# A change to a kernel

A Trainium2 kernel in raw Bass. Each change is traced through the code before it is run; then its result is given, and at the end why.

## The inputs

From the reference program:

~~~python
kernel_name = 'mk_decoder_preln_d1_seqx_r2_042e71'
~~~

The reference program's inputs, by name, type and shape:

~~~text
x: float32 [2, 2048, 512]
ctx_1024: float32 [2, 77, 512]
mask_BxS2_bk0: bool [2, 77]
L0_attn_Wq: float32 [512, 512]
L0_attn_bq: float32 [512]
L0_attn_Wk: float32 [512, 512]
L0_attn_bk: float32 [512]
L0_attn_Wv: float32 [512, 512]
L0_attn_bv: float32 [512]
L0_xattn_Wq: float32 [512, 32]
L0_xattn_bq: float32 [32]
L0_xattn_Wk: float32 [512, 32]
L0_xattn_bk: float32 [32]
L0_xattn_Wv: float32 [512, 32]
L0_xattn_bv: float32 [32]
L0_xattn_Wout: float32 [512, 512]
L0_xattn_bout: float32 [512]
L0_ffn_Wg: float32 [8, 512]
L0_ffn_W1: float32 [8, 512, 2048]
L0_ffn_W2: float32 [8, 1024, 512]
~~~

## The kernel

This version passes the check below. Parts that the changes do not touch are left out, as marked.

~~~python
from contextlib import ExitStack
import concourse.bass as bass
from concourse import mybir
F32 = mybir.dt.float32
F32R = mybir.dt.float32r
BF16 = mybir.dt.bfloat16
U32 = mybir.dt.uint32
I32 = mybir.dt.int32
U8 = mybir.dt.uint8
ALU = mybir.AluOpType
ACT = mybir.ActivationFunctionType
AX = mybir.AxisListType
P = 128
D = 512
KC = D // P
NB, S = 2, 2048
N = NB * S
GT = 512
NG = S // GT
TI = GT // P
# ... lines 21 to 24 left out
CK, XH = 77, 32
PADW = 96
EX, TOPK, INNER = 8, 2, 1024
CAP = int(N * TOPK * 1.25 / EX)
ET = CAP // P
# ... lines 30 to 32 left out
STG = 4
CHUNKS = [4, 4, 2]
GROUPS = NB * NG
# ... lines 36 to 47 left out
SOON, SOON_TILES = GROUPS - 2, 2
SOON_SLOTS = SOON_TILES * P
# ... lines 50 to 52 left out
TABLE = TRASH + N * TOPK
# ... lines 54 to 56 left out
def late_until(g, place):
    return sum(len(jobs) for at, jobs in LATE_AT.items() if at <= (g, place))
def decoder(nc, x, wq, wk, wv, bq, bk, bv, ctxT, xwqT, xbq, xwk, xbk, xwv4, xbv4, wout, bout,
            mask, wg, w1, w2, out):
    x3d = nc.dram_tensor("x3_rows", (N + P, D), F32, kind="Internal").ap()
    table = nc.dram_tensor("slot_table", (TABLE, 2), U32, kind="Internal").ap()
    spill = nc.dram_tensor("late_xT", (2, 2, P, KC * GT), F32, kind="Internal").ap()
# ... lines 64 to 72 left out
    def keep(name, shape, dt=F32):
        return place(name, shape, dt, keep_at)
# ... lines 75 to 91 left out
    tok = keep("tok", [P, TI, TOPK])
    toki = keep("toki", [P, TI, TOPK], I32)
    trash = keep("trash", [P, TI, TOPK])
    trashi = keep("trashi", [P, TI, TOPK], I32)
# ... lines 96 to 112 left out
    topi = keep("topi", [P, TI, EX], U32)
    gd_raw = keep("gd_raw", [P, TI])
    gd = keep("gd", [P, TI])
    ge = keep("ge", [P, TI])
    gs = keep("gs", [P, TI])
    gate = keep("gate", [P, TI, TOPK])
    ef = keep("ef", [P, TI, TOPK])
    oh = keep("oh", [P, TI, TOPK, EX])
    hot = keep("hot", [P, TI, EX], BF16)
    pos = keep("pos", [P, TI, EX])
    ohp = keep("ohp", [P, TI, TOPK, EX])
# ... lines 124 to 134 stand in the diff
    need_i = keep("need_i", [1, EX])
    zero8 = keep("zero8", [1, EX])
    metaf = keep("metaf", [1, 4, EX + 1])
    meta = keep("meta", [1, 4, EX + 1], U32)
    offs = keep("offs", [P, TI, TOPK])
    efs = keep("efs", [P, TI, TOPK])
    unused = keep("unused", [P, 1])
    used_soon = keep("used_soon", [P, 1])
    etab_soon = keep("etab_soon", [P, SOON_TILES, 2], U32)
    etab_next = keep("etab_next", [P, ET, 2], U32)
    etab = keep("etab", [P, len(CHUNKS) * TI, 2], U32)
    tabinit = keep("tabinit", [P, (EX + 1) * ET + SOON_TILES, 2], I32)
# ... lines 147 to 152 left out
    for q in range(2):
        slot_at.append(front_at[0])
        xT.append((fr(f"xT{q}_hi", [P, KC, GT], F32R), fr(f"xT{q}_lo", [P, KC, GT], F32R)))
    q_at = front_at[0]
    qT = [fr(f"qT{g}", [P, KC, GT]) for g in range(EARLY)]
# ... lines 158 to 174 left out
    zrow = fr("zrow", [P, D])
# ... lines 176 to 182 left out
    def alias(name, shape, dt, at):
        return place(name, shape, dt, [at])
# ... lines 185 to 187 left out
    xT2 = alias("xT2", [P, KC, GT], F32, one_at + 8192 * 6)
# ... lines 189 to 218 left out
    stage = [ff(f"stage{i}", [P, 1024]) for i in range(STG)]
    w2_hi = ff("w2_hi", [P, FJ, D], F32R)
    w2_lo = ff("w2_lo", [P, FJ, D], F32R)
    hg_hi = ff("hg_hi", [P, FJ, GT], F32R)
    hg_lo = ff("hg_lo", [P, FJ, GT], F32R)
    xe_hi = ff("xe_hi", [P, KC, GT], F32R)
    xe_lo = ff("xe_lo", [P, KC, GT], F32R)
    xg = ff("xg", [P, TI, D])
    gl = [ff(f"gl{i}", [P, GT]) for i in range(2)]
    hp = [ff(f"hp{i}", [P, GT]) for i in range(2)]
    ost = [ff(f"ost{i}", [P, D]) for i in range(4)]
    assert base + ffn_at[0] <= nc.sbuf_usable_end, ffn_at
    with ExitStack() as ctx:
        pg = ctx.enter_context(nc.psum_tensor("pg", [P, 4, 512], F32))
        pt = [ctx.enter_context(nc.psum_tensor(f"pt{i}", [P, 512], F32)) for i in range(2)]
        pj = [ctx.enter_context(nc.psum_tensor(f"pj{i}", [P, 512], F32)) for i in range(2)]
        def sem(name):
            return ctx.enter_context(nc.semaphore(name))
# ... lines 237 to 301 left out
        s_x2t = sem("x2_tile_ready")
        s_neg3 = sem("x2_means_ready")
        s_rstd3 = sem("x2_rstd_ready")
        s_xn3 = sem("xn3_ready")
        s_lg = sem("logits_ready")
        s_gd = sem("gate_diff_ready")
        s_ge = sem("gate_exp_ready")
        s_hot = sem("onehot_ready")
# ... lines 310 to 318 stand in the diff
        s_wst = [sem(f"w_piece_loaded{i}") for i in range(STG)]
# ... lines 320 to 325 stand in the diff
        s_xet = sem("xe_psum_ready")
        s_xehi = sem("xe_hi_ready")
        s_xelo = sem("xe_lo_ready")
        s_h = sem("h_psum_ready")
        s_gl = sem("gelu_ready")
        s_hp = sem("gelu_gate_ready")
        s_hghi = sem("hg_hi_ready")
        s_hglo = sem("hg_lo_ready")
        s_y = sem("expert_out_psum_ready")
        s_yev = sem("expert_out_scaled")
        s_add = sem("rows_added")
# ... lines 337 to 343 stand in the diff
        def wait_alone(engine, semaphore, value):
            if not isinstance(value, int):
                engine.to_reg(value)
            engine.wait_ge(s_const, 2)
            engine.wait_ge(semaphore, value)
        def rows_ready(engine, s):
            if s:
                engine.wait_ge(s_xn, s)
# ... lines 352 to 354 left out
        def _(sp):
# ... lines 356 to 376 left out
            sp.dma_start(table_t, tabinit[:].bitcast(U32)).then_inc(s_init, 16)
# ... lines 378 to 398 left out
            def dst(s):
                t = stage[s % STG]
                return t[:] if s < W1P else t[:].rearrange("p (f n) -> p f n", f=2)
            def first_pieces(pieces):
                for s in pieces:
                    if s >= STG:
                        sp.wait_ge(s_w_lo, s - STG + 1)
                    sp.dma_start(dst(s), piece(0, s)).then_inc(s_wst[s % STG], 16)
            for g in range(GROUPS):
                if g == GROUPS - 2:
# ... lines 409 to 415 stand in the diff
                if g == SOON:
                    first_pieces(range(STG, STG + 2))
                if g == GROUPS - 1:
                    first_pieces(range(STG + 2, STG + 6))
                for q in range(2):
                    if g == RELOAD_AT[q]:
                        sp.wait_ge(s_proj, JA + (q + 1) * KC)
                        sp.wait_ge(s_spill, 64)
                        for half in range(2):
                            sp.dma_start(xT[q][half][:].bitcast(F32).rearrange("p k t -> p (k t)"), spill[q, half]
                                         ).then_inc(s_reload[q], 16)
                sp.wait_ge(s_xn3, (g + 1) * TI)
                sp.dma_start(x3_g[g], xn3[:]).then_inc(s_x3, 16)
                if g + 4 < GROUPS:
# ... lines 430 to 441 stand in the diff
                        sp.wait_ge(s_etc, e)
                        sp.dma_start(etab_next[:], table_t[:, bass.ds(e * ET + SOON_TILES, ET)]).then_inc(s_etab, 16)
                    sp.wait_ge(s_w_lo, e * WP + s - STG + 1)
                    if s < W1P:
                        src = w1[bass.ds(e, 1), s].rearrange("o p n -> (o p) n")
                    else:
                        src = w2[bass.ds(e, 1)].rearrange("o (q f p) n -> (o q) p f n",
                                                          q=W2P, p=P)[s - W1P]
                    sp.dma_start(dst(s), src).then_inc(s_wst[s % STG], 16)
            sp.wait_ge(s_etc, EX)
            sp.dma_start(etab_next[:], table_t[:, EX * ET + SOON_TILES:(EX + 1) * ET + SOON_TILES]).then_inc(s_etab, 16)
            tiles = sp.value_load(meta[0:1, 1, EX:EX + 1], min_val=0, max_val=EX * ET + SOON_TILES)
            wait_alone(sp, s_add, 16 + 16 * tiles)
        @block.gpsimd
        def _(pool):
# ... lines 457 to 462 left out
            def inverse_std(q):
                step(p.tensor_scalar(var_e[q][:], mv[q][:, :, 1], LN_EPS, None, ALU.add))
                return p.tensor_tensor(rstd[q][:], var_e[q][:], half_neg[:], ALU.pow)
            def inverse_std_of(q, squares):
                step(p.tensor_scalar(var_e[q][:], squares[:], 1.0 / D, LN_EPS, ALU.mult, ALU.add))
                return p.tensor_tensor(rstd[q][:], var_e[q][:], half_neg[:], ALU.pow)
            def rstd_in(s):
# ... lines 470 to 474 left out
                p.tensor_scalar(neg_mean[0][:], mv[0][:, :, 0], -1.0, None, ALU.mult)
                step(inverse_std(0))
                p.tensor_tensor(shift[0][:], neg_mean[0][:], rstd[0][:], ALU.mult).then_inc(s_rstd, 1)
# ... lines 478 to 481 left out
            p.memset(zrow[:], 0.0)
# ... lines 483 to 485 left out
            step(p.iota(tabinit[:, :, 0], pattern=[[0, (EX + 1) * ET + SOON_TILES]], base=N, channel_multiplier=1))
# ... lines 487 to 496 left out
            p.memset(metaf[:, 1, 0:1], float(SOON_TILES))
            p.memset(metaf[:, 2, 0:1], 1.0)
            p.iota(iota8i[:], pattern=[[1, EX]], base=0, channel_multiplier=0)
            p.iota(toki[:], pattern=[[P, TI], [0, TOPK]], base=0, channel_multiplier=1)
            p.iota(trashi[:], pattern=[[TOPK * P, TI], [P, TOPK]], base=TRASH,
                   channel_multiplier=1).then_inc(s_const, 1)
            pool.wait_ge(s_const, 2)
            p.dma_start(out[N:N + P, :], zrow[:]).then_inc(s_add, 16)
            def k_sums(s, tiles):
                for i in tiles:
# ... lines 507 to 511 left out
                    else:
                        pool.wait_ge(s_ks, s * TI + i)
                        ins = p.tensor_tensor(k_sum[:], k_sum[:], kf[i % 2][:], ALU.add)
                    ins.then_inc(s_ks, 1)
            for s in range(GROUPS):
                if s == 0:
                    k_sums(s, range(2))
                if s + 1 < GROUPS:
                    rstd_in(s + 1)
# ... lines 521 to 527 stand in the diff
                    if s == 0:
                        pool.wait_ge(s_o, TI)
                    p.tensor_tensor(qT[s // KC][:, s % KC, :], fe[s % 2][:], frl[s % 2][:],
                                    ALU.add).then_inc(s_fmq, 1)
            def rstd_1(g):
                pool.wait_ge(s_sq, max(8 * g, TI))
                inverse_std_of(0, sq1).then_inc(s_rstd1, 1)
            def sigma(g):
                pool.wait_ge(s_s2, g + 1)
                step(p.tensor_scalar(sig[:, 0], mv2[:, :, 1], CK / (CK - 1.0), None, ALU.mult))
                p.tensor_tensor(sig[:, 1], sig[:, 0], half_pos[:], ALU.pow).then_inc(s_sig, 1)
            def norm3(g):
                pool.wait_ge(s_sq, min(8 * g + 12, 8 * GROUPS))
                if g:
                    pool.wait_ge(s_xn3, g * TI)
                step(inverse_std_of(1, sq3))
                p.tensor_tensor(shift[1][:], neg3[:], rstd[1][:], ALU.mult).then_inc(s_rstd3, 1)
# ... lines 545 to 555 stand in the diff
                for i in range(SOON_TILES):
                    p.indirect_dma_start(
                        out=xg[:, i, :], out_offset=None, in_=x3d,
                        in_offset=bass.IndirectOffsetOnAxis(ap=etab_soon[:, i, 0:1], axis=0)).then_inc(s_xg, 16)
            def add_soon():
                for i in range(SOON_TILES):
                    pool.wait_ge(s_yev, i + 2)
                    pool.wait_ge(s_add, 16 + 16 * i)
# ... lines 564 to 579 stand in the diff
            for g in range(GROUPS):
                if g >= 1:
                    scatter(g - 1, range(0, TI * TOPK // 2 - 1))
                    late_q(late(g - 1, 1))
                    scatter(g - 1, range(TI * TOPK // 2 - 1, TI * TOPK - 2))
                late_q(late(g - 1, 2))
                if g + 1 < GROUPS:
                    if g >= 1:
                        scatter(g - 1, range(TI * TOPK - 2, TI * TOPK))
                    rstd_1(g + 1)
# ... lines 590 to 602 stand in the diff
                        out=xg[:, i, :], out_offset=None, in_=x3d,
# ... lines 604 to 622 stand in the diff
                tb_next = pool.value_load(meta[0:1, 1, bass.ds(e + 1, 1)], min_val=SOON_TILES, max_val=EX * ET + SOON_TILES)
                wait_alone(pool, s_add, 16 + 16 * tb)
                p.tensor_copy(etab[:, 0:ET], etab_next[:]).then_inc(s_etc, 1)
                wait_alone(pool, s_etc, e + 1)
# ... lines 627 to 633 stand in the diff
                def add_rows(c):
                    for i in range(CHUNKS[c]):
                        t = 4 * c + i
                        wait_alone(pool, s_yev, tb + t + 2)
                        wait_alone(pool, s_add, 16 + 16 * (tb + t))
                        p.indirect_dma_start(
                            out=out, out_offset=bass.IndirectOffsetOnAxis(ap=etab[:, t, 0:1], axis=0),
                            in_=ost[i][:], in_offset=None, compute_op=ALU.add).then_inc(s_add, 16)
                with pool.If(count > 4 * P):
                    ahead(0, CHUNKS[1], False)
                    add_rows(0)
                    with pool.If(count > 8 * P):
                        ahead(1, CHUNKS[2], False)
                        add_rows(1)
                        ahead(2, CHUNKS[0], True)
                        add_rows(2)
                    with pool.Else():
                        ahead(1, CHUNKS[0], True)
                        add_rows(1)
                with pool.Else():
                    ahead(0, CHUNKS[0], True)
# ... lines 655 to 657 left out
        def _(act):
# ... lines 659 to 735 left out
            def turned_rows(to, tiles, bank):
                for i in tiles:
                    turned(to[:, :, i * P:(i + 1) * P], (bank + i) % 2)
            def late_q(jobs):
                for s in jobs:
# ... lines 741 to 745 left out
                    i, c = s % 2, slice(s % KC, s % KC + 1)
# ... lines 747 to 753 left out
            def squares(g, pair, means, negative, to):
                act.wait_ge(means, 2 * g + pair + 1)
                for i in range(2 * pair, 2 * pair + 2):
# ... lines 757 to 760 left out
                    a.activation(junk[i % 2][:], xr[g % 4][:, i, :], ACT.Square, bias=negative[:, i:i + 1],
                                 accum_out=to[:, i:i + 1]).then_inc(s_sq, 1)
# ... lines 763 to 780 left out
            def gate_exp(g):
                act.wait_ge(s_gd, g + 1)
                a.activation(ge[:], gd[:], ACT.Exp).then_inc(s_ge, 1)
# ... lines 784 to 786 left out
            def split(e, s):
                act.wait_ge(s_wst[s % STG], e * (16 * WP // STG) + 16 * (s // STG + 1))
                a.activation(w_dst(s), stage[s % STG][:], ACT.Copy).then_inc(s_w_hi, 1)
# ... lines 790 to 802 left out
            for g in range(GROUPS):
# ... lines 804 to 809 left out
                    turned_rows(xT2, range(2), 1)
                    late_q(late(g, 0))
                    squares_1(g + 1, 1)
                    turned_rows(xT2, range(2, TI), 1)
                if g == GROUPS - 1:
                    rows_hi(0, range(SOON_TILES))
                    for s in range(2, STG):
                        split(0, s)
                squares_3(g)
# ... lines 819 to 826 stand in the diff
                if j < FJ:
                    act.wait_ge(s_h, j + 1)
                    if j >= 2:
                        act.wait_ge(s_hp, j - 1)
                    a.activation(gl[j % 2][:, 0:SOON_SLOTS], pg[:, j % 2, 0:SOON_SLOTS], ACT.Gelu).then_inc(s_gl, 1)
                if j >= 1:
                    act.wait_ge(s_hp, j)
                    a.activation(soon_hi[:, j - 1, :], hp[(j - 1) % 2][:, 0:SOON_SLOTS], ACT.Copy).then_inc(s_hghi, 1)
                if j == 0:
                    split(0, STG)
                if j == 1:
                    split(0, STG + 1)
                    split(0, STG + 2)
                if j == 2:
                    normalise3(GROUPS - 1)
                if j == 3:
                    split(0, STG + 3)
                if j == 4:
# ... lines 845 to 851 stand in the diff
                rows_hi(SOON_TILES, range(2 * i, 2 * i + 2))
            act.wait_ge(s_meta, 1)
            with act.Fori(0, EX) as e:
                count = act.value_load(meta[0:1, 0, bass.ds(e, 1)], min_val=0, max_val=CAP)
                tb = act.value_load(meta[0:1, 1, bass.ds(e, 1)], min_val=SOON_TILES, max_val=EX * ET + SOON_TILES)
                ib = act.value_load(meta[0:1, 2, bass.ds(e, 1)], min_val=1, max_val=EX * 3 + 1)
                three_chunks = act.value_load(meta[0:1, 3, bass.ds(e, 1)], min_val=0, max_val=1)
                with act.Fori(0, len(CHUNKS)) as c:
                    left = act.snap(count - c * (4 * P), min_val=-8 * P, max_val=CAP)
                    first = act.snap(tb + c * 4, min_val=SOON_TILES, max_val=EX * ET + 10)
                    next_is_full = act.snap(three_chunks * (c % 2) < 1, min_val=0, max_val=1)
                    following = act.snap(first + 2 + (c < 2) * 2, min_val=2, max_val=EX * ET + 14)
# ... lines 864 to 866 left out
                    def out_scaled(i):
# ... lines 868 to 871 left out
                        a.activation(ost[i][:], pj[i % 2][:], ACT.Copy,
                                     scale=etab[:, bass.ds(c * 4 + i, 1), 1:2].rearrange("p o w -> p (o w)").bitcast(F32)
# ... lines 874 to 879 left out
                    with act.If(left > 0):
                        for j in range(FJ + 1):
# ... lines 882 to 891 left out
                            if j < 2:
                                with act.If(own_weights > 0):
                                    act.wait_ge(s_y, first + 1)
                                    for s in range(W1P + 2 * j, W1P + 2 * j + 2):
                                        split(e, s)
                            if j >= 1:
                                with act.If(weights_next > 0):
                                    split(e + 1, j - 1)
# ... lines 900 to 908 left out
        def _(pe):
# ... lines 910 to 950 left out
            def xattn_scores():
                pe.wait_ge(s_xev, 1)
                for m in range(KC):
                    to = pt[1][:, m * NB * CK:(m + 1) * NB * CK] if m < 3 else pt[0][:, 0:NB * CK]
                    mm(to, xwqT_sb[:, m * P:(m + 1) * P], kT[:], start=True, stop=True)
# ... lines 956 to 977 left out
            def project(s):
                x_hi, x_lo = xT[s % 2]
                for j in range(JOBS[s]):
# ... lines 981 to 1002 left out
                    if j < TI:
                        tk = slice(j * P, (j + 1) * P)
# ... lines 1005 to 1011 left out
                    else:
                        q_job(o, slice((j - TI) * P, (j - TI + 1) * P), x_hi, x_lo)
            def gram(s, tiles):
                if s % NG == 0 and tiles[0] == 0 and s:
                    pe.wait_ge(s_gev, 2 * (s // NG))
                for i in tiles:
                    pe.wait_ge(s_xnlo, s * TI + i + 1)
                    pe.wait_ge(s_klo, s * TI + i + 1)
                    for c in range(KC):
                        m = slice(c * P, (c + 1) * P)
# ... lines 1022 to 1028 left out
            def keys_values(b):
# ... lines 1030 to 1034 left out
                for m in range(KC):
                    cols = slice(m * P, (m + 1) * P)
# ... lines 1037 to 1056 left out
            def late_q(g, place):
                for s in late(g, place):
# ... lines 1059 to 1068 left out
                    q_job(pj[BANK[s]][:], slice(s % KC * P, (s % KC + 1) * P), *xT[s // KC % 2])
# ... lines 1070 to 1096 left out
            def turn_x1(g, tiles):
                at = {}
                for i in tiles:
                    pe.wait_ge(s_x1, g * TI + i + 1)
                    to = bank((1 + i) % 2)
                    for k in range(KC):
                        ins = nc.tensor.transpose(to[:, k * P:(k + 1) * P], xr[g % 4][:, i, k * P:(k + 1) * P],
                                                  ident[:])
                    ins.then_inc(s_bt, 1)
                    at[i] = nt[0]
                return at
            def scores(g, at):
# ... lines 1109 to 1111 left out
                for i in range(TI):
                    pe.wait_ge(s_btev, at[i])
# ... lines 1114 to 1117 left out
            def turn_exp(g):
                pe.wait_ge(s_e, g + 1)
                to = bank(0)
                for i in range(TI):
                    ins = nc.tensor.transpose(to[0:CK, i * P:(i + 1) * P], sc[:, i, :], ident[:])
                ins.then_inc(s_bt, 1)
                return nt[0]
            def sums(g, at):
                b = g // NG
                pe.wait_ge(s_btev, at)
# ... lines 1128 to 1150 left out
            def turn_soon():
                pe.wait_ge(s_xg, 16 * SOON_TILES)
                for i in range(SOON_TILES):
# ... lines 1154 to 1193 left out
            def turn_first_rows(tiles):
                for i in tiles:
                    pe.wait_ge(s_xg0[i], 16)
                    if i >= 2:
                        pe.wait_ge(s_xelo, SOON_TILES + i - 1)
# ... lines 1199 to 1201 left out
            pe.wait_ge(s_xelo, SOON_TILES)
            for j in range(FJ):
# ... lines 1204 to 1208 left out
                for half in range(2):
                    m = slice(half * P, (half + 1) * P)
# ... lines 1211 to 1218 left out
            for i in range(SOON_TILES):
                m = slice(i * P, (i + 1) * P)
# ... lines 1221 to 1227 left out
                if i == 0:
                    pe.wait_ge(s_meta, 1)
                    for r, value in ((at_e, 0), (at_c, 0), (at_first, SOON_TILES), (at_done, FJ)):
# ... lines 1231 to 1233 left out
            with pe.Fori(0, EX * len(CHUNKS)):
                with pe.If(pe.snap(at_e, min_val=0, max_val=EX) < EX):
# ... lines 1236 to 1238 left out
                    first = pe.snap(at_first, min_val=SOON_TILES, max_val=EX * ET + SOON_TILES)
                    done = pe.snap(at_done, min_val=FJ, max_val=(EX * 3 + 1) * FJ)
                    following = pe.snap(first + 2 + (c < 2) * 2, min_val=2, max_val=EX * ET + 14)
                    def up(tiles):
                        w = tiles * P
                        pe.wait_ge(s_xelo, following)
                        for j in range(FJ):
# ... lines 1246 to 1248 left out
                            for half in range(2):
                                m = slice(half * P, (half + 1) * P)
# ... lines 1251 to 1262 left out
                    def out_tile(i):
                        m = slice(i * P, (i + 1) * P)
# ... lines 1265 to 1284 left out
                    gathered = pe.snap((first + (c < 2) * 2) * 16 + next_is_full * 32, min_val=32,
                                       max_val=16 * (EX * ET + 18))
# ... lines 1287 to 1290 left out
                    pe.reg_load(at_next, meta[0:1, 0, bass.ds(e + 1, 1)])
# ... lines 1292 to 1310 left out
        def _(dve):
# ... lines 1312 to 1318 left out
            def link(ins):
                links[0] += 1
                ins.then_inc(s_dve, 1)
                dve.wait_ge(s_dve, links[0])
# ... lines 1323 to 1332 left out
            def normalise_first():
                dve.wait_ge(s_rstd, 1)
                for i in range(TI):
                    v.tensor_scalar(xn[:, i, :], x_in[:, i, :], mv[0][:, i, 0:1], rstd[0][:, i:i + 1],
                                    ALU.subtract, ALU.mult).then_inc(s_xn0, 1)
            def key_bias(s, j):
# ... lines 1339 to 1342 left out
                v.tensor_tensor(kb[j % 2][:], pj[j % 2][:], bk_all[:], ALU.add).then_inc(s_kb, 1)
# ... lines 1344 to 1352 left out
            def job(s, j):
# ... lines 1354 to 1361 left out
                v.scalar_tensor_tensor(dst, fe[j % 2][:], 1.0, frl[j % 2][:], ALU.min, ALU.add
# ... lines 1363 to 1376 left out
            def xattn_inputs():
                dve.wait_ge(s_const, 2)
                v.tensor_copy(iota8[:], iota8i[:]).then_inc(s_hglo, 1)
                v.tensor_copy(tok[:], toki[:])
                v.tensor_copy(trash[:], trashi[:])
                dve.wait_ge(s_xattn_in, 16 * XATTN_LOADS)
                dve.wait_ge(s_wout_in, 16 * WOUT_LOADS)
                v.tensor_scalar(maskc[:], mask_sb[:], -1e-32, None, ALU.mult)
                v.tensor_copy(bq_b[:], xbq_sb[:].broadcast_to([XH, P]))
                link(v.tensor_reduce(xwq_sum[:], xwqT_sb[:], AX.X, ALU.add))
                link(v.tensor_scalar(xwq_sum[:], xwq_sum[:], 1.0 / D, None, ALU.mult))
                v.tensor_scalar(xwqT_sb[:], xwqT_sb[:], xwq_sum[:], None, ALU.subtract)
            def xattn_keys_out():
                dve.wait_ge(s_xset, 1)
                v.tensor_scalar(kT[:], pt[0][0:XH, 0:NB * CK], xbk_sb[:], float(D) ** -0.5, ALU.add, ALU.mult)
                v.tensor_scalar(vT[:], pt[0][:, 256:256 + NB * CK], xbv_sb[:], None, ALU.add)
                for k in range(KC):
                    ins = v.scalar_tensor_tensor(wgp[:, k, :], pt[1][:, 0:EX], -1.0 / D, wg_sb[:, k, :],
                                                 ALU.mult, ALU.add)
# ... lines 1396 to 1417 left out
            def next_stats(s):
                dve.wait_ge(s_xin, 16 * s)
                dve.wait_ge(s_rstd, s)
                link(stats(x_in, 0, range(TI)))
# ... lines 1422 to 1425 left out
            link(ins)
# ... lines 1427 to 1443 left out
            for s in range(GROUPS):
# ... lines 1445 to 1448 left out
                if s == 0:
# ... lines 1450 to 1452 left out
                    v.tensor_scalar(bq_neg[:], bq_c[:], -1.0, None, ALU.mult)
# ... lines 1454 to 1459 left out
                for j in range(JOBS[s] + 2):
# ... lines 1461 to 1470 left out
                    if j == 0 and ahead:
                        link(stats(x_in, 0, range(2, TI)))
# ... lines 1473 to 1488 left out
            def attention_out(g, pair):
# ... lines 1490 to 1495 left out
                for q in range(2):
                    dve.wait_ge(s_o, g * TI + 2 * pair + q + 1)
                    ins = v.tensor_scalar(den[:, q], pg[:, 2 * q:2 * q + 2, HD:HD + 3 * HW + 1:HW],
                                          Z_EPS, None, ALU.add)
                link(ins)
                for q in range(2):
                    ins = v.reciprocal(zz[:, q], den[:, q])
                link(ins)
                for q in range(2):
                    v.tensor_tensor(
                        kf[q][:].rearrange("p (a h c) -> p a h c", a=2, h=4),
                        pg[:, 2 * q:2 * q + 2, 0:4 * HW].rearrange("p a (h w) -> p a h w", w=HW)[:, :, :, 0:HD],
                        zz[:, q].unsqueeze(3).broadcast_to([P, 2, 4, HD]), ALU.mult).then_inc(s_oev, 1)
                dve.wait_ge(s_oev, g * TI + 2 * pair + 2)
                for q in range(2):
                    i = 2 * pair + q
                    v.scalar_tensor_tensor(x1[:, i, :], kf[q][:], 1.0, x1[:, i, :], ALU.mult, ALU.add,
                                           accum_out=sum1[:, i:i + 1]).then_inc(s_x1, 1)
                dve.wait_ge(s_x1, g * TI + 2 * pair + 2)
                two = slice(2 * pair, 2 * pair + 2)
                v.tensor_scalar(neg1[:, two], sum1[:, two], -1.0 / D, None, ALU.mult).then_inc(s_neg1, 1)
            def score_stats(g):
                dve.wait_ge(s_rstd1, g + 1)
                dve.wait_ge(s_s, g + 1)
                for i in range(TI):
                    ins = v.scalar_tensor_tensor(sc[:, i, :], pj[0][:, i * PADW:i * PADW + CK], rstd[0][:, i:i + 1],
                                                 sbias[:, g // NG, :], ALU.mult, ALU.add)
# ... lines 1523 to 1528 left out
                link(ins)
# ... lines 1530 to 1532 left out
            def softmax(g):
                dve.wait_ge(s_sig, g + 1)
                link(v.tensor_scalar(sig[:, 2], sig[:, 1], SIG_EPS, None, ALU.add))
                link(v.reciprocal(sig[:, 3], sig[:, 2]))
                v.scalar_tensor_tensor(nbias[:], mv2[:, :, 0], -1.0, sig[:, 3], ALU.mult, ALU.mult).then_inc(s_ex, 1)
            def logits(g):
# ... lines 1539 to 1543 left out
                link(v.tensor_tensor(lgs[:], lgs[:], sinv[:].unsqueeze(2).broadcast_to([P, TI, EX]), ALU.mult))
                v.tensor_tensor(lg[:], lgs[:], lgx[g % 2][:], ALU.add).then_inc(s_lg, 1)
            def route(g):
# ... lines 1547 to 1549 left out
                link(ins)
                for i in range(TI):
                    ins = v.max_index(topi[:, i, :], top[:, i, :], lg[:, i, :])
                link(v.tensor_tensor(gd_raw[:], top[:, :, 1], top[:, :, 0], ALU.subtract))
                link(v.tensor_copy(ef[:], topi[:, :, 0:TOPK]))
                link(v.tensor_tensor(oh[:].rearrange("p i k e -> p (i k) e"),
                                     ef[:].rearrange("p i k -> p (i k)").unsqueeze(2).broadcast_to([P, TI * TOPK, EX]),
                                     iota8[:].unsqueeze(1).broadcast_to([P, TI * TOPK, EX]), ALU.is_equal))
                v.tensor_tensor(hot[:], oh[:, :, 0, :], oh[:, :, 1, :], ALU.add).then_inc(s_hot, 1)
                link(v.tensor_scalar(offs[:], ef[:], 0.5, float(SOON_SLOTS) if g < SOON else used_soon[:, 0:1],
                                     ALU.is_gt, ALU.mult))
                link(v.scalar_tensor_tensor(efs[:], ef[:], float(CAP), offs[:], ALU.mult, ALU.add))
            def cross_out(g):
                x2 = xr[g % 4]
                for i in range(TI):
                    dve.wait_ge(s_x2p, g * TI + i + 1)
                    v.scalar_tensor_tensor(x2[:, i, :], pg[:, i, :], sinv[:, i:i + 1], x2[:, i, :],
                                           ALU.mult, ALU.add, accum_out=sum3[:, i:i + 1]).then_inc(s_x2t, 1)
                    if i % 2:
                        two = slice(i - 1, i + 1)
                        dve.wait_ge(s_x2t, g * TI + i + 1)
                        v.tensor_scalar(neg3[:, two], sum3[:, two], -1.0 / D, None, ALU.mult).then_inc(s_neg3, 1)
            def gate_diff(g):
                dve.wait_ge(s_rstd3, g + 1)
                v.tensor_tensor(gd[:], gd_raw[:], rstd[1][:], ALU.mult).then_inc(s_gd, 1)
            def positions_out(g):
                dve.wait_ge(s_pos, g + 1)
                link(v.tensor_tensor(pos[:], pj[1][:, 0:TI * EX].rearrange("p (i e) -> p i e", e=EX),
                                     carry[:].unsqueeze(1).broadcast_to([P, TI, EX]), ALU.add))
                v.tensor_tensor(carry[:], pj[1][:, TI * EX:(TI + 1) * EX], carry[:], ALU.add).then_inc(s_posev, 1)
            def gates(g):
                dve.wait_ge(s_ge, g + 1)
                link(v.tensor_scalar(gs[:], ge[:], 1.0, None, ALU.add))
                link(v.reciprocal(gate[:, :, 0], gs[:]))
                link(v.tensor_tensor(gate[:, :, 1], ge[:], gate[:, :, 0], ALU.mult))
            def slots(g):
                dve.wait_ge(s_posev, g + 1)
                link(v.tensor_tensor(ohp[:], oh[:], pos[:].unsqueeze(2).broadcast_to([P, TI, TOPK, EX]), ALU.mult))
                link(v.tensor_reduce(pe_[:], ohp[:], AX.X, ALU.add))
                v.scalar_tensor_tensor(slot[:], pe_[:], 0.0 if g < SOON else unused[:, 0:1], efs[:], ALU.add, ALU.add)
                link(v.tensor_scalar(kept[:], pe_[:], float(CAP), None, ALU.is_lt))
                link(v.tensor_tensor(slot[:], slot[:], trash[:], ALU.subtract))
                link(v.tensor_tensor(slot[:], slot[:], kept[:], ALU.mult))
                if g == SOON - 1:
                    link(v.tensor_scalar(unused[:], carry[:, 0:1], -1.0, float(SOON_SLOTS), ALU.mult, ALU.add))
# ... lines 1595 to 1614 stand in the diff
                for i in tiles:
                    dve.wait_ge(s_xehi, first + i + 1)
                    low(xe_lo[:, :, i * P:(i + 1) * P], pt[i % 2][:].rearrange("p (k t) -> p k t", k=KC),
                        xe_hi[:, :, i * P:(i + 1) * P]).then_inc(s_xelo, 1)
            def w_parts(s):
                if s < W1P:
                    return [t[:, s].rearrange("p k n -> p (k n)") for t in (w1_lo, w1_hi)]
                return [t[:, 2 * (s - W1P):2 * (s - W1P) + 2].rearrange("p f n -> p (f n)") for t in (w2_lo, w2_hi)]
            def split(e, s):
                dve.wait_ge(s_w_hi, e * WP + s + 1)
                lo, hi = w_parts(s)
                low(lo, stage[s % STG][:], hi).then_inc(s_w_lo, 1)
# ... lines 1627 to 1632 left out
            for g in range(GROUPS):
# ... lines 1634 to 1636 left out
                else:
                    for s in range(2):
                        split(0, s)
# ... lines 1640 to 1643 left out
                if more_groups:
                    cross_out(g)
                    positions_out(g)
                    score_stats(g + 1)
                    slots(g)
                    gate_diff(g)
                    softmax(g + 1)
                    gates(g)
                    pack_tokens(g)
                else:
                    cross_out(g)
# ... lines 1655 to 1663 stand in the diff
                step(v.tensor_scalar(cnt[:, 0:1], cnt[:, 0:1], used_soon[0:1, 0:1], 1.0, ALU.subtract, ALU.max))
                v.tensor_copy(metaf[:, 0, 0:EX], cnt[:])
                v.tensor_scalar(more[:, 0, :], cnt[:], float(CHUNKS[0] * P), None, ALU.is_gt)
                step(v.tensor_scalar(more[:, 1, :], cnt[:], float((CHUNKS[0] + CHUNKS[1]) * P), None, ALU.is_gt))
                v.scalar_tensor_tensor(need_i[:], more[:, 0, :], 1.0, more[:, 1, :], ALU.add, ALU.add)
                step(v.tensor_scalar(need_t[:], more[:, 0, :], float(CHUNKS[1]), float(CHUNKS[0]), ALU.mult, ALU.add))
                step(v.scalar_tensor_tensor(need_t[:], more[:, 1, :], float(CHUNKS[2]), need_t[:], ALU.mult, ALU.add))
                v.tensor_tensor_scan(metaf[:, 1, 1:EX + 1], need_t[:], zero8[:], float(SOON_TILES), ALU.add, ALU.add)
                step(v.tensor_tensor_scan(metaf[:, 2, 1:EX + 1], need_i[:], zero8[:], 1.0, ALU.add, ALU.add))
                step(v.tensor_copy(metaf[:, 3, 0:EX], more[:, 1, :]))
                v.tensor_copy(meta[:], metaf[:]).then_inc(s_meta, 1)
            for j in range(FJ + 1):
                if j < FJ:
                    dve.wait_ge(s_gl, j + 1)
                    dve.wait_ge(s_hglo, max(j, 1))
                    v.tensor_tensor(hp[j % 2][:, 0:SOON_SLOTS], gl[j % 2][:, 0:SOON_SLOTS],
                                    pg[:, 2 + j % 2, 0:SOON_SLOTS], ALU.mult).then_inc(s_hp, 1)
                if j >= 1:
                    dve.wait_ge(s_hghi, j)
                    dve.wait_ge(s_hp, j)
                    low(soon_lo[:, j - 1, :], hp[(j - 1) % 2][:, 0:SOON_SLOTS], soon_hi[:, j - 1, :]).then_inc(s_hglo, 1)
                if j == 4:
                    dve.wait_ge(s_out, 16 * (GROUPS - 1))
                if j < FJ:
# ... lines 1688 to 1697 stand in the diff
                count = dve.value_load(meta[0:1, 0, bass.ds(e, 1)], min_val=0, max_val=CAP)
                tb = dve.value_load(meta[0:1, 1, bass.ds(e, 1)], min_val=SOON_TILES, max_val=EX * ET + SOON_TILES)
                ib = dve.value_load(meta[0:1, 2, bass.ds(e, 1)], min_val=1, max_val=EX * 3 + 1)
                three_chunks = dve.value_load(meta[0:1, 3, bass.ds(e, 1)], min_val=0, max_val=1)
                with dve.Fori(0, len(CHUNKS)) as c:
                    left = dve.snap(count - c * (4 * P), min_val=-8 * P, max_val=CAP)
                    next_is_full = dve.snap(three_chunks * (c % 2) < 1, min_val=0, max_val=1)
                    following = dve.snap(tb + c * 4 + 2 + (c < 2) * 2, min_val=2, max_val=EX * ET + 14)
                    done = dve.snap((ib + c) * FJ, min_val=FJ, max_val=(EX * 3 + 3) * FJ)
# ... lines 1707 to 1713 left out
                    with dve.If(left > 0):
                        for j in range(FJ + 1):
                            if j < FJ:
                                dve.wait_ge(s_gl, done + (j + 1))
                                dve.wait_ge(s_hglo, done + max(j, 1))
                                v.tensor_tensor(hp[j % 2][:], gl[j % 2][:], pg[:, 2 + j % 2, :],
                                                ALU.mult).then_inc(s_hp, 1)
# ... lines 1721 to 1724 left out
                            if j < 2:
                                with dve.If(own_weights > 0):
                                    for s in range(W1P + 2 * j, W1P + 2 * j + 2):
                                        split(e, s)
                            if j >= 1:
                                with dve.If(weights_next > 0):
                                    split(e + 1, j - 1)
# ... lines 1732 to 1734 left out
def kernel(x, ctx_1024, mask_BxS2_bk0, L0_attn_Wq, L0_attn_bq, L0_attn_Wk, L0_attn_bk, L0_attn_Wv,
# ... lines 1736 to 1742 left out
    arrays = {
        "x": a(x).reshape(N, D),
# ... lines 1745 to 1762 left out
    args["out"] = nc.dram_tensor("out_rows", (N + P, D), F32, kind="ExternalOutput").ap()
    decoder(nc, **args)
    r = run_bass_kernel_spmd(nc, [arrays], core_ids=[0])
    return r.results[0]["out_rows"][:N].reshape(NB, S, D)
~~~

## The check

Each version is built for the chip and then run in the instruction-level simulator with its race detector on. The run must end, and the outputs must be finite and agree with the reference within bounds. A version can fail by a data race, a semaphore race, a deadlock, NaN or inf, wrong values, a read of memory that it has not written, or a refusal by the build. The simulator fills memory that was never written with NaN and refuses most reads of bytes that still belong to an earlier tile.

## Change 1, to the kernel above

~~~diff
--- before.py
+++ after.py
@@ -124,11 +124,8 @@
     pe_ = keep("pe_", [P, TI, TOPK])
     kept = keep("kept", [P, TI, TOPK])
     slot = keep("slot", [P, TI, TOPK])
-    dest = keep("dest", [P, TI * TOPK], U32)
-    dest_tok = keep("dest_tok", [P, TI * TOPK], U32)
-    pack_last = keep("pack_last", [P, TI * TOPK, 2], U32)
-    dest_gate = keep("dest_gate", [P, TI * TOPK], U32)
-    pack = keep("pack", [P, TI * TOPK, 2], U32)
+    dest = [keep(f"dest{b}", [P, TI * TOPK], U32) for b in range(2)]
+    pack = [keep(f"pack{b}", [P, TI * TOPK, 2], U32) for b in range(2)]
     cnt = keep("cnt", [1, EX])
     more = keep("more", [1, 2, EX])
     need_t = keep("need_t", [1, EX])
@@ -310,9 +307,8 @@
         s_pos = sem("positions_psum_ready")
         s_posev = sem("positions_copied")
         s_dest = sem("slots_ready")
-        s_scat = sem("slots_written")
-        s_gates = sem("last_gates_ready")
-        s_gscat = sem("last_gates_written")
+        s_scat = [sem(f"slots_written{b}") for b in range(2)]
+        s_zero = sem("spare_rows_zeroed")
         s_out = sem("x2_stored")
         s_x3 = sem("x3_stored")
         s_meta = sem("meta_ready")
@@ -320,6 +316,7 @@
         s_w_hi = sem("w_hi_ready")
         s_w_lo = sem("w_lo_ready")
         s_etab = sem("expert_table_loaded")
+        s_etab_first = sem("first_chunk_table_loaded")
         s_etc = sem("expert_table_copied")
         s_xg0 = [sem(f"first_rows_gathered{i}") for i in range(CHUNKS[0])]
         s_xg = sem("rows_gathered")
@@ -337,7 +334,6 @@
         x_g = x.rearrange("(g i p) d -> g p i d", g=GROUPS, i=TI, p=P)
         out_g = out[0:N, :].rearrange("(g i p) d -> g p i d", g=GROUPS, i=TI, p=P)
         x3_g = x3d[0:N, :].rearrange("(g i p) d -> g p i d", g=GROUPS, i=TI, p=P)
-        table_words = table.rearrange("t (w o) -> (t w) o", o=1)
         table_t = table[0:TRASH, :].rearrange("(t p) w -> p t w", p=P)
         XATTN_LOADS, WOUT_LOADS, WQ_LOADS, WV_LOADS = 7, 5, 2, 2
         block = ctx.enter_context(nc.Block())
@@ -409,7 +405,8 @@
                     sp.wait_ge(s_o, GROUPS * TI)
                     first_pieces(range(STG))
                 if g == SOON:
-                    sp.wait_ge(s_scat, 16 + 16 * TI * TOPK * SOON)
+                    for b in range(2):
+                        sp.wait_ge(s_scat[b], 16 * TI * TOPK * (SOON // 2))
                     sp.dma_start(etab_soon[:], table_t[:, 0:SOON_TILES]).then_inc(s_etab, 16)
                 sp.wait_ge(s_x2t, (g + 1) * TI)
                 sp.dma_start(out_g[g], xr[g % 4][:]).then_inc(s_out, 16)
@@ -430,12 +427,12 @@
                     sp.wait_ge(s_out, 16 * (g + 1))
                     sp.dma_start(xr[g % 4][:], x_g[g + 4]).then_inc(s_xr[g % 4], 16)
             first_pieces(range(STG + 6, WP))
-            sp.wait_ge(s_scat, 16 + 16 * TI * TOPK * GROUPS)
-            sp.dma_start(etab_next[:], table_t[:, SOON_TILES:SOON_TILES + ET]).then_inc(s_etab, 16)
-            for i in range(CHUNKS[0]):
-                sp.wait_ge(s_xg0[i], 16)
-            sp.wait_ge(s_gscat, 16 * TI * TOPK)
-            sp.dma_start(etab_next[:], table_t[:, SOON_TILES:SOON_TILES + ET]).then_inc(s_etab, 16)
+            for b in range(2):
+                sp.wait_ge(s_scat[b], 16 * TI * TOPK * (GROUPS // 2))
+            sp.dma_start(etab_next[:, 0:CHUNKS[0], :], table_t[:, SOON_TILES:SOON_TILES + CHUNKS[0]]
+                         ).then_inc(s_etab_first, 16)
+            sp.dma_start(etab_next[:, CHUNKS[0]:ET, :], table_t[:, SOON_TILES + CHUNKS[0]:SOON_TILES + ET]
+                         ).then_inc(s_etab, 16)
             with sp.Fori(1, EX) as e:
                 for s in range(WP):
                     if s == STG // 2:
@@ -521,7 +518,7 @@
                 k_sums(s, range(2 if s == 0 else 0, TI))
                 if s == 1:
                     p.dma_start(x3d[SOON * GT:N + P, :].rearrange("(r p) d -> p r d", p=P),
-                                zrow[:].unsqueeze(1).to_broadcast([P, (N + P - SOON * GT) // P, D])).then_inc(s_scat, 16)
+                                zrow[:].unsqueeze(1).to_broadcast([P, (N + P - SOON * GT) // P, D])).then_inc(s_zero, 16)
             def late_q(jobs):
                 for s in jobs:
                     pool.wait_ge(s_lfeat, s + 1)
@@ -545,11 +542,9 @@
             def scatter(g, columns):
                 pool.wait_ge(s_dest, g + 1)
                 for c in columns:
-                    to, at, words = ((table, dest, pack[:, c, :]) if g < GROUPS - 1 else
-                                     (table_words, dest_tok, pack_last[:, c, 0:1]))
                     p.indirect_dma_start(
-                        out=to, out_offset=bass.IndirectOffsetOnAxis(ap=at[:, c:c + 1], axis=0),
-                        in_=words, in_offset=None).then_inc(s_scat, 16)
+                        out=table, out_offset=bass.IndirectOffsetOnAxis(ap=dest[g % 2][:, c:c + 1], axis=0),
+                        in_=pack[g % 2][:, c, :], in_offset=None).then_inc(s_scat[g % 2], 16)
             def gather_soon():
                 pool.wait_ge(s_etab, 16)
                 pool.wait_ge(s_x3, 16 * SOON)
@@ -564,16 +559,10 @@
                     p.indirect_dma_start(
                         out=out, out_offset=bass.IndirectOffsetOnAxis(ap=etab_soon[:, i, 0:1], axis=0),
                         in_=ost[i][:], in_offset=None, compute_op=ALU.add).then_inc(s_add, 16)
-            def scatter_last_gates():
-                pool.wait_ge(s_gates, 1)
-                for c in range(TI * TOPK):
-                    p.indirect_dma_start(
-                        out=table_words, out_offset=bass.IndirectOffsetOnAxis(ap=dest_gate[:, c:c + 1], axis=0),
-                        in_=pack_last[:, c, 1:2], in_offset=None).then_inc(s_gscat, 16)
             late_q(late(-1, 0))
             rstd_1(0)
             pool.wait_ge(s_init, 16)
-            pool.wait_ge(s_scat, 16)
+            pool.wait_ge(s_zero, 16)
             pool.wait_ge(s_add, 16)
             sigma(0)
             late_q(late(-1, 1))
@@ -590,13 +579,12 @@
                 late_q(late(g, 0))
                 if g + 1 == GROUPS:
                     scatter(g - 1, range(TI * TOPK - 2, TI * TOPK))
-                    scatter(g, range(TI * TOPK // 2))
                 norm3(g)
                 if g + 1 < GROUPS:
                     sigma(g + 1)
                 if g == SOON:
                     gather_soon()
-            scatter(GROUPS - 1, range(TI * TOPK // 2, TI * TOPK))
+            scatter(GROUPS - 1, range(TI * TOPK))
             def gather(src_tab, t0, tiles):
                 for i in range(tiles):
                     p.indirect_dma_start(
@@ -604,19 +592,18 @@
                         in_offset=bass.IndirectOffsetOnAxis(ap=src_tab[:, t0 + i, 0:1], axis=0)
                     ).then_inc(s_xg, 16)
             pool.wait_ge(s_meta, 1)
-            pool.wait_ge(s_etab, 32)
+            pool.wait_ge(s_etab_first, 16)
             pool.wait_ge(s_x3, 16 * GROUPS)
             pool.wait_ge(s_xet, SOON_TILES)
             for i in range(CHUNKS[0]):
                 p.indirect_dma_start(
                     out=xg[:, i, :], out_offset=None, in_=x3d,
                     in_offset=bass.IndirectOffsetOnAxis(ap=etab_next[:, i, 0:1], axis=0)).then_inc(s_xg0[i], 16)
-            scatter_last_gates()
             pool.wait_ge(s_out, 16 * GROUPS)
             add_soon()
             for i in range(CHUNKS[0]):
                 pool.wait_ge(s_xg0[i], 16)
-            pool.wait_ge(s_etab, 48)
+            pool.wait_ge(s_etab, 32)
             with pool.Fori(0, EX) as e:
                 count = pool.value_load(meta[0:1, 0, bass.ds(e, 1)], min_val=0, max_val=CAP)
                 tb = pool.value_load(meta[0:1, 1, bass.ds(e, 1)], min_val=SOON_TILES, max_val=EX * ET + SOON_TILES)
@@ -627,7 +614,7 @@
                 def ahead(c, tiles, from_next):
                     wait_alone(pool, s_xet, tb + 4 * c + CHUNKS[c])
                     if from_next:
-                        wait_alone(pool, s_etab, 16 * (e + 4))
+                        wait_alone(pool, s_etab, 16 * (e + 3))
                         gather(etab_next, 0, tiles)
                     else:
                         gather(etab, 4 * (c + 1), tiles)
@@ -819,8 +806,8 @@
                 if g == GROUPS - 2:
                     for s in range(2):
                         split(0, s)
+                gate_exp(g)
                 if g + 1 < GROUPS:
-                    gate_exp(g)
                     score_exp(g + 1)
                     late_q(late(g, 1))
             for j in range(FJ + 1):
@@ -845,7 +832,6 @@
                     act.wait_ge(s_out, 16 * (GROUPS - 1))
                 if 4 <= j < FJ:
                     split(0, W1P + j - 4)
-            gate_exp(GROUPS - 1)
             for i in range(SOON_TILES):
                 act.wait_ge(s_y, i + 2)
                 a.activation(ost[i][:], pj[i][:], ACT.Copy, scale=etab_soon[:, i, 1:2].bitcast(F32)).then_inc(s_yev, 1)
@@ -1595,20 +1581,15 @@
                     link(v.tensor_scalar(unused[:], unused[:], 0.0, None, ALU.max))
                     link(v.tensor_scalar(used_soon[:], unused[:], -1.0, float(SOON_SLOTS), ALU.mult, ALU.add))
             def pack_tokens(g):
-                dve.wait_ge(s_scat, 16 + 16 * TI * TOPK * g)
-                v.tensor_tensor(dest[:], slot[:].rearrange("p i k -> p (i k)"),
+                if g >= 2:
+                    dve.wait_ge(s_scat[g % 2], 16 * TI * TOPK * (g // 2))
+                v.tensor_tensor(dest[g % 2][:], slot[:].rearrange("p i k -> p (i k)"),
                                 trash[:].rearrange("p i k -> p (i k)"), ALU.add)
-                v.tensor_copy(pack[:, :, 0], tok[:].rearrange("p i k -> p (i k)"))
-                pack_gates(pack).then_inc(s_dest, 1)
+                v.tensor_copy(pack[g % 2][:, :, 0], tok[:].rearrange("p i k -> p (i k)"))
+                pack_gates(pack[g % 2]).then_inc(s_dest, 1)
                 dve.wait_ge(s_dest, g + 1)
                 v.tensor_scalar(tok[:], tok[:], float(GT), None, ALU.add)
                 link(v.tensor_scalar(trash[:], trash[:], float(GT * TOPK), None, ALU.add))
-            def pack_last_tokens():
-                link(v.tensor_tensor(slot[:], slot[:], trash[:], ALU.add))
-                flat = slot[:].rearrange("p i k -> p (i k)")
-                v.tensor_scalar(dest_tok[:], flat, 2.0, None, ALU.mult)
-                v.tensor_copy(pack_last[:, :, 0], tok[:].rearrange("p i k -> p (i k)")).then_inc(s_dest, 1)
-                v.tensor_scalar(dest_gate[:], flat, 2.0, 1.0, ALU.mult, ALU.add)
             def pack_gates(to):
                 return v.tensor_copy(to[:].bitcast(F32)[:, :, 1], gate[:].rearrange("p i k -> p (i k)"))
             def rows_lo_of(first, tiles):
@@ -1655,9 +1636,11 @@
                     rows_lo_of(0, range(SOON_TILES))
                     positions_out(g)
                     slots(g)
-                    pack_last_tokens()
-                    for s in range(2, STG):
-                        split(0, s)
+                    split(0, 2)
+                    gate_diff(g)
+                    split(0, 3)
+                    gates(g)
+                    pack_tokens(g)
             def counts():
                 n[0] = 0
                 step(v.tensor_scalar(cnt[:], carry[0:1, :], float(CAP), 1.0, ALU.min, ALU.max))
@@ -1688,10 +1671,6 @@
                     split(0, STG + j)
                 if j == 1:
                     counts()
-                if j == 3:
-                    gate_diff(GROUPS - 1)
-            gates(GROUPS - 1)
-            pack_gates(pack_last).then_inc(s_gates, 1)
             rows_lo_of(SOON_TILES, range(CHUNKS[0]))
             dve.wait_ge(s_meta, 1)
             with dve.Fori(0, EX) as e:
~~~

### Trace

**1. Hunks in order.**
- Keeps: `dest`, `dest_tok`, `pack_last`, `dest_gate` and `pack` become lists `dest[2]` and `pack[2]`.
- Semaphores: `s_scat` becomes a list of two. `s_gates` and `s_gscat` go. `s_zero` and `s_etab_first` come.
- `table_words` goes.
- SP at `g == SOON`: two waits of `16 * 8 * 3`.
- SP tail: two waits of `16 * 8 * 4`, then two partial loads of `etab_next`, with the gather waits removed.
- Pool: the zero DMA increments `s_zero`. `scatter` indexes by `g % 2`. `scatter_last_gates` goes, the early half scatter of group 7 goes, and the `s_etab` constants drop by 16.
- ACT: `gate_exp(7)` moves before the `j` loop.
- DVE: `pack_tokens` uses parity and waits only for `g >= 2`. Group 7 runs `gate_diff`, `gates` and `pack_tokens` before the `j` loop.

**2. Space, names, shapes.** The old keeps take 32+32+64+32+64 = 224 bytes per partition and the new ones 2·32+2·64 = 192, so space shrinks. Semaphores lose three and gain four, a net of one. `CAP` = 4096·2·1.25/8 = 1280 and `ET` = 10. The partial loads are [P,4,2] from tiles 2 to 5 and [P,6,2] from tiles 6 to 11. Both sides match.

**3. Can DVE overwrite a buffer that a scatter still reads?** There are 8 scatters per group, each adding 16, so 128 per group. At g=0 and g=1 each buffer is fresh. At g=2, `dve.wait_ge(s_scat[0], 128)` needs all of group 0. At g=3, `s_scat[1]` needs 128, which is group 1. At g=6, `s_scat[0]` needs 384, groups 0, 2 and 4. At g=7, `s_scat[1]` needs 384, groups 1, 3 and 5. Every wait equals the total issued so far on that semaphore, because group g's scatters follow `pool.wait_ge(s_dest, g + 1)`, which that same DVE pass raises afterwards. The Trainium skill's DMA page warns that two DMAs in flight on one semaphore can fill each other's counts; a wait for the full total is not open to that.

**4. SP waits against later increments.** At g=6, SP wants 384 on both semaphores. Could group 6 add to `s_scat[0]` before SP has waited? Pool issues `scatter(6, ...)` in iteration 7, after `gather_soon`, whose `pool.wait_ge(s_etab, 16)` needs the load that SP issues after its waits. This also orders the read of table tiles 0 and 1 before the scatters of group 6. The final waits want 512 each: groups 0, 2, 4, 6 and groups 1, 3, 5, 7. Those are the full totals.

**5. Overlap of groups.** Scatters of g-1 may now be in flight when g is packed. Can two of them collide in `table`? Kept slots are distinct through the `carry` positions. Dropped ones take `trash`, which advances by `GT * TOPK` = 1024 each group and ends at `N * TOPK` = 8192 rows. Rows are unique. Eight scatters of one group were already unordered against each other. Table initialisation is closed by `pool.wait_ge(s_init, 16)`.

**6. The zero DMA.** SP's x3 stores for groups 6 and 7 write rows that this DMA zeroes. SP formerly saw its 16 inside `s_scat`. Now Pool does `pool.wait_ge(s_zero, 16)` before any scatter, and SP at g=6 waits on scatters issued after that. The order is carried through Pool.

**7. Does the move of the last gates form a cycle?** The chain for g=7:
- DVE `pack_tokens(7)` needs `gates(7)`, so `s_ge` 8.
- ACT `gate_exp(7)` needs `s_gd` 8, from DVE `gate_diff(7)`.
- That needs `s_rstd3` 8, from Pool `norm3(7)`.
- That needs `s_sq` min(68, 64) = 64 and `s_xn3` 28.

ACT issues `squares_3(7)` just before `gate_exp(7)`, which gives 64. It depends on `s_neg3`, raised by DVE's `cross_out(7)`, ahead of `gate_diff`. Pool reaches `norm3(7)` after `scatter(6)`, which needs only `s_dest` 7. The old half scatter of group 7 stood before `norm3`, and with the new packing it would have closed a cycle. It is removed, and `scatter(GROUPS - 1, range(TI * TOPK))` stands after the loop. The place of `normalise3(6)` is left out. The printed `j == 2` call covers only group 7, and none of the lines from `squares_3` to the `j` loop calls it.

**8. DVE neighbours in group 7.** `rows_lo_of(0, ...)` needs `s_xehi`, raised by `rows_hi`, which ACT issues before `squares_3`. `split(0, 2)` and `split(0, 3)` need `s_w_hi` 3 and 4, also raised by ACT before `squares_3`. `positions_out(7)` waits on `s_pos` 8 from PE in unprinted lines; it already stood before DVE's `j` loop. But ACT now waits in `gate_exp(7)` before its `s_h` work: could PE need that work for `s_pos`? The line giving `s_pos` is left out. No printed line links them. SP pieces 6 and 7 wait for `s_w_lo` 3 and 4, and 8 and 9 for 5 and 6; the latter come from the `j` loop, and no part of the gate chain waits on SP's x3 store of group 7.

**9. Data of group 7.** `gd_raw` comes from `route`, linked. `gd` and `ge` are rewritten after `gates(6)` waited for `s_ge` 7. `slots(7)` ends with `link(slot * kept)`, and `gates` links each product before `pack_gates`. `dest` is slot plus trash in row units, addressed on `table` with rows of two words. The old word addresses were 2·row and 2·row+1, so the contents match. The extra advance of `tok` and `trash` has no later reader. The last write of each buffer, `pack_gates`, raises `s_dest` behind the `dest` write on the same in-order engine.

**10. Table counts downstream.** `s_etab` is 16 after the soon load and 32 after tiles 4 to 9. In `sp.Fori(1, EX)` the load for expert e brings 32+16e: 48 for e=1 and 144 for e=7. The closing load makes 160. Pool at e=0 wants 16·3 = 48 and at e=7 wants 160. Each matches the table of e+1. The next load cannot add to the wait for 32, since it needs `s_etc` 1, raised by the copy after that wait.

**11. Partial loads against gathers.** The gathers read `etab_next[:, i, 0:1]` for i under 4, bytes 0 to 31, behind `s_etab_first` 16. The second load writes bytes 32 to 79, so they are disjoint. The copy to `etab` is after both waits. SP no longer waits for `s_xg0`, but its overwrite for expert 1 waits for `s_etc` 1, and Pool raises that after `pool.wait_ge(s_xg0[i], 16)`. The first four gates now travel in the same scatters, complete before the load.

**12. Weighing.** No printed line yields a race, a wrong count or a cycle. The riskiest new access is DVE's write of `dest[g % 2]` and `pack[g % 2]` while the other parity's scatters fly; `dve.wait_ge(s_scat[g % 2], 16 * TI * TOPK * (g // 2))` closes it. The remaining doubt is the unseen PE order around `s_pos` against the earlier `gate_exp(7)`. The forecast is a pass.

Verdict before the run: it passes the check (chance of passing: 88 in 100).

### Result

The version passed the check. It also gave the right result on a Trainium2 chip.

## Why change 1 passed

A near version failed with a semaphore race:

~~~text
SemaphoreRace: Pool (I-1056) waits for semaphore $198 expert_table_loaded >= 32, which can be met by SP (I-355) (incremented it to 32) and also by SP (I-356) (incremented it to 48): on hardware the wait may pass after either.
~~~

From that version to this one:

~~~diff
--- before.py
+++ after.py
@@ -317,4 +317,5 @@
         s_w_lo = sem("w_lo_ready")
         s_etab = sem("expert_table_loaded")
+        s_etab_first = sem("first_chunk_table_loaded")
         s_etc = sem("expert_table_copied")
         s_xg0 = [sem(f"first_rows_gathered{i}") for i in range(CHUNKS[0])]
@@ -429,7 +430,8 @@
             for b in range(2):
                 sp.wait_ge(s_scat[b], 16 * TI * TOPK * (GROUPS // 2))
-            for tiles in (slice(0, CHUNKS[0]), slice(CHUNKS[0], ET)):
-                sp.dma_start(etab_next[:, tiles, :], table_t[:, SOON_TILES + tiles.start:SOON_TILES + tiles.stop]
-                             ).then_inc(s_etab, 16)
+            sp.dma_start(etab_next[:, 0:CHUNKS[0], :], table_t[:, SOON_TILES:SOON_TILES + CHUNKS[0]]
+                         ).then_inc(s_etab_first, 16)
+            sp.dma_start(etab_next[:, CHUNKS[0]:ET, :], table_t[:, SOON_TILES + CHUNKS[0]:SOON_TILES + ET]
+                         ).then_inc(s_etab, 16)
             with sp.Fori(1, EX) as e:
                 for s in range(WP):
@@ -591,5 +593,5 @@
                     ).then_inc(s_xg, 16)
             pool.wait_ge(s_meta, 1)
-            pool.wait_ge(s_etab, 32)
+            pool.wait_ge(s_etab_first, 16)
             pool.wait_ge(s_x3, 16 * GROUPS)
             pool.wait_ge(s_xet, SOON_TILES)
@@ -602,5 +604,5 @@
             for i in range(CHUNKS[0]):
                 pool.wait_ge(s_xg0[i], 16)
-            pool.wait_ge(s_etab, 48)
+            pool.wait_ge(s_etab, 32)
             with pool.Fori(0, EX) as e:
                 count = pool.value_load(meta[0:1, 0, bass.ds(e, 1)], min_val=0, max_val=CAP)
@@ -613,5 +615,5 @@
                     wait_alone(pool, s_xet, tb + 4 * c + CHUNKS[c])
                     if from_next:
-                        wait_alone(pool, s_etab, 16 * (e + 4))
+                        wait_alone(pool, s_etab, 16 * (e + 3))
                         gather(etab_next, 0, tiles)
                     else:
~~~

The easiest place to break is the split load of `etab_next`. SP issues tiles 0 to 3 and tiles 4 to 9 back to back, and Pool must gather after the first alone. This version gives the first load its own count, `s_etab_first`, and Pool waits with `pool.wait_ge(s_etab_first, 16)`. The second load raises `s_etab` from 16 to 32, and `pool.wait_ge(s_etab, 32)` stands before `etab_next` is copied.

In the near version both loads did `.then_inc(s_etab, 16)`, and Pool waited for 32. The message names SP I-355 (to 32) and I-356 (to 48), likely the first and second slice. The rule comes from the message and the skill's DMA page: a load's 16 increments come from engines that finish independently, so part of the second load can fill the count while the first is incomplete. `etab_next[:, i, 0:1]` could then be read before it is loaded. That harm on a chip is not run.

The later loads on `s_etab` stay apart. The load for expert 1 waits for `s_etc` 1, which Pool raises after its wait for 32. In `scatter`, `s_scat[g % 2]` is safe because each wait asks for the full total issued: 384 per parity at `SOON`, 512 at the end.

The trace in hindsight. The forecast was right. Steps 10 and 11 decide it: `s_etab` runs 16, 32, 48 up to 160, and the two loads touch bytes 0 to 31 and 32 to 79 under separate semaphores. The rule that a shared count can be filled by a later DMA was stated in step 3 for `s_scat`; it was never applied to ask why the first load needs `s_etab_first`. Step 12 ranked the `dest` and `pack` reuse as riskiest instead. Steps 7 and 8 rested on left-out lines: the place of `normalise3(6)` and the PE order around `s_pos`. The pass and the chip result show that neither deadlocks.

To carry over. When one DMA load is split into two issued back to back and a consumer waits for the first only, check that the first has its own semaphore, since increments of the second can meet a wait on a shared one. Then recount every later wait on the old semaphore.
